# A change to a kernel

A Trainium2 kernel in raw Bass. Each change is traced through the code before it is run; then its result is given, and at the end why.

## The inputs

The reference program's inputs, by name, type and shape:

~~~text
x: float32 [1, 4096, 512]
ctx_1024: float32 [1, 3202, 512]
g_xattn: float32 [1]
g_ffn: float32 [1]
L0_xattn_w_sim: float32 [1536]
L0_xattn_b_sim: float32 [1]
L0_xattn_W_qv: float32 [2048, 512]
L0_xattn_b_qv: float32 [512]
L0_ffn_w_router: float32 [512, 8]
L0_ffn_b_router: float32 [8]
L0_ffn_w1: float32 [8, 512, 2048]
L0_ffn_b1: float32 [8, 2048]
L0_ffn_w2: float32 [8, 2048, 512]
L0_ffn_b2: float32 [8, 512]
~~~

## The kernel

This version passes the check below. Parts that the changes do not touch are left out, as marked.

~~~python
from contextlib import ExitStack
import concourse.bass as bass
from concourse import mybir
ALU = mybir.AluOpType
ACT = mybir.ActivationFunctionType
F32 = mybir.dt.float32
F16 = mybir.dt.float16
I32 = mybir.dt.int32
U32 = mybir.dt.uint32
AX = mybir.AxisListType
RMAX = bass.bass_isa.ReduceOp.max
P = 128
# ... lines 13 to 15 left out
LN_SCALE = 2.0 ** 10
P_SCALE = 2.0 ** 15
# ... lines 18 to 20 left out
NEVER = -1e30
class Steps:
    def __init__(self, eng, sem, call, per, start=0):
        self.eng, self.sem, self.per, self.n = eng, sem, per, 0
        self.base = call * per + start
    def step(self, instruction):
        instruction.then_inc(self.sem, 1)
        self.n += 1
        assert self.n <= self.per
    def wait(self):
        self.eng.wait_ge(self.sem, self.base + self.n)
    def link(self, instruction):
        self.step(instruction)
        self.wait()
# ... lines 35 to 40 left out
def cutter(arena):
    off = [0]
    def take(shape, dtype, at=None):
        n = 1
        for s in shape:
            n *= s
        words = n * (2 if dtype == F16 else 4) // 4
        a = off[0] if at is None else at
        if at is None:
            off[0] += words
        assert a + words <= arena.shape[1], (a + words, arena.shape)
        v = arena[:, a:a + words]
        if dtype != F32:
            v = v.bitcast(dtype)
        names = "abcdef"[:len(shape)]
        if len(shape) > 1:
            v = v.rearrange(f"p ({' '.join(names)}) -> p {' '.join(names)}",
                            **{names[i]: shape[i] for i in range(1, len(shape))})
        return v
    return take, off
class ExpertWeights:
    CH = 8
    SK = 6
    def __init__(self, nc, st, arena, at, w1, b1, w2):
        def sem(name):
            return st.enter_context(nc.semaphore(name))
        self.w1, self.b1, self.w2 = w1, b1, w2
        self.E, self.D, self.F = E, D, F = w1.shape
        self.KD, self.KF = D // P, F // P
        take, _ = cutter(arena[:, at:])
        self.w1s = take([2, self.KD * F], F16)
        self.w2s = None
        self.raw = take([self.KD * F], F32)
# ... lines 74 to 84 left out
    def load(self, sp, e, second):
        D, F, KF = self.D, self.F, self.KF
# ... lines 87 to 145 left out
class MergeOperands:
    def __init__(self, nc, st, arena, at, NB, w_qv, b_qv, g_x, g_f, w_r, b_r, hc):
        def sem(name):
            return st.enter_context(nc.semaphore(name))
        self.w_qv, self.b_qv, self.g_x, self.g_f, self.w_r, self.b_r, self.hc = w_qv, b_qv, g_x, g_f, w_r, b_r, hc
        self.D = D = w_qv.shape[1]
        self.KD = KD = D // P
        self.FT = FT = 3 * KD
        E = w_r.shape[1]
        take, off = cutter(arena)
# ... lines 156 to 164 left out
        take, _ = cutter(arena[:, at:])
# ... lines 166 to 174 left out
        self.w_loaded = [sem(f"w_loaded_{n}") for n in range(4)]
        self.p_loaded, self.mx_done, self.mx_router, self.mx_all, self.prep, self.w_hi, self.w_lo, self.t_done = (
            sem(s) for s in ("p_loaded", "mx_done", "mx_router", "mx_all", "prep", "w_hi", "w_lo", "t_done"))
        self.f_loaded = [sem("f_loaded_0"), sem("f_loaded_1")]
        self.x_loaded = [sem("x2_loaded_0"), sem("x2_loaded_1")]
        self.y_done = sem("y_done")
    def load_block(self, sp, x, feats, b, v):
        rows = bass.ds(b * 256, 256)
        sp.dma_start(self.ft[v].rearrange("p f s k i -> p (f s k i)"),
                     feats[bass.ds(b, 1)].rearrange("o p f c -> (o p) (f c)")).then_inc(self.f_loaded[v], 16)
        sp.dma_start(self.x2[v], x[rows, :].rearrange("(q p) d -> p q d", p=P)).then_inc(self.x_loaded[v], 16)
    def load_small(self, sp):
        sp.dma_start(self.bqb, self.b_qv.partition_broadcast(P)).then_inc(self.p_loaded, 16)
        sp.dma_start(self.brb, self.b_r.partition_broadcast(P)).then_inc(self.p_loaded, 16)
        sp.dma_start(self.gx, self.g_x.partition_broadcast(P)).then_inc(self.p_loaded, 16)
        sp.dma_start(self.gf, self.g_f.partition_broadcast(P)).then_inc(self.p_loaded, 16)
# ... lines 191 to 196 left out
    def sum_part(self, act, n):
        act.wait_ge(self.w_loaded[n], 16)
        size = self.KD * self.D
        act.activation(self.Wt.rearrange("p c s d -> p (c s d)")[:, 0:size],
                       self.W.rearrange("p c d -> p (c d)")[:, n * size:(n + 1) * size], ACT.Abs,
                       accum_out=self.mx[:, n:n + 1]).then_inc(self.mx_done, 1)
# ... lines 203 to 216 left out
        s.link(dve.scalar_tensor_tensor(out=t1[:, 0:1], in0=mx[:, 3:4], scalar=32.0, in1=mx[:, 0:1],
                                        op0=ALU.mult, op1=ALU.add))
        s.link(dve.tensor_scalar(t1[:, 0:1], t1[:, 0:1], 1 / LN_SCALE, TINY, ALU.mult, ALU.max))
        s.link(dve.scalar_tensor_tensor(out=t1[:, 1:2], in0=mx[:, 2:3], scalar=32.0, in1=mx[:, 1:2],
                                        op0=ALU.mult, op1=ALU.max))
        s.link(dve.scalar_tensor_tensor(out=u, in0=t1[:, 1:2], scalar=cinv, in1=t1[:, 0:1],
                                        op0=ALU.mult, op1=ALU.max))
# ... lines 224 to 235 left out
        s.step(dve.scalar_tensor_tensor(out=wrs[:, :, 1, :], in0=wr, scalar=rsc[:, 0:1], in1=wrs[:, :, 0, :],
                                        op0=ALU.mult, op1=ALU.subtract))
# ... lines 238 to 261 left out
    def merge(self, pe, q, out):
        pe.wait_ge(self.f_loaded[0], 16)
        for k in range(self.FT):
            pe.wait_ge(self.w_lo, k + 1)
            for s, r in ((0, 0), (0, 1), (1, 0)):
                mm = pe.matmul(out[:, q, :], self.ft[0][:, k // self.KD, s, k % self.KD, q * P:(q + 1) * P],
                               self.Wt[:, k, r, :], start=(k + s + r == 0), stop=(k == self.FT - 1 and s == 1))
        mm.then_inc(self.y_done, 1)
    def low(self, dve, k):
        dve.wait_ge(self.w_hi, k + 1)
        dve.scalar_tensor_tensor(out=self.Wt[:, k, 1, :], in0=self.W[:, k, :],
                                 scalar=self.sc3[:, k // self.KD:k // self.KD + 1],
                                 in1=self.Wt[:, k, 0, :], op0=ALU.mult, op1=ALU.subtract).then_inc(self.w_lo, 1)
def attention(nc, ps, arena, cst, x, ctx, w_sim, b_sim, feats, rows, hc_out, mg):
    D = x.shape[1]
    KD = D // P
    NI, J = x.shape[0], ctx.shape[0]
    IB = 256
    NB = NI // IB
    QT = IB // P
    JT = -(-J // P)
    NP = JT // 2
    FT = mg.FT
    JR = J - (JT - 1) * P
    AHEAD = 5
# ... lines 287 to 297 stand in the diff
    at = off[0]
    ctxN = take([JT, 2, D], F16)
    raw = take([JT, D], F32, at)
    prob = take([3, 2, 2, IB], F16)
    M = take([2, IB], F32)
    Mc = take([IB], F32)
    Mb = take([2, IB], F32)
    L = take([2, IB], F32)
# ... lines 306 to 318 stand in the diff
    wq = take([2, KD], F32)
    wmx = take([2], F32)
    bound, qp2, qscale = take([1], F32), take([1], F32), take([1], F32)
# ... lines 322 to 335 stand in the diff
    psS_first = ps[:, 0:2, :]
    psA = ps[:, 2:6, 0:IB]
    psT = [ps[:, 2 + h, :].bitcast(F16).rearrange("p (c i) -> p c i", i=P) for h in range(2)]
    psE = ps[:, 6, :].bitcast(F16).rearrange("p (c i) -> p c i", i=P)
    psL = ps[:, 6, 0:IB]
    psC = ps[:, 7, :]
    with ExitStack() as st:
        def sem(name):
            return st.enter_context(nc.semaphore(name))
        const_loaded, made, tail_zero, tail_loaded, setup = (sem(s) for s in (
            "const_loaded", "made", "tail_zero", "tail_loaded", "setup"))
        GROUPS = 5
        GT = (JT - 1) // GROUPS
        assert GT * GROUPS == JT - 1
        ctx_loaded = [sem(f"ctx_loaded_{g}") for g in range(GROUPS)]
        g_step, g_all, q_all = (sem(s) for s in ("g_step", "g_all", "q_all"))
        c_hi, c_lo, c_kept, ct_done, ct_act, ct_dve = (sem(s) for s in (
            "c_hi", "c_lo", "c_kept", "ct_done", "ct_act", "ct_dve"))
        x_loaded, ln_step, ln_sd, ln_hi, ln_t, et_ready, et_out, q_step, q_hi = (sem(s) for s in (
            "x_loaded", "ln_step", "ln_sd", "ln_hi", "ln_t", "et_ready", "et_out", "q_step", "q_hi"))
        qk_done, scores_ready, max_done, sub_done, exp_done, hi_done, p_ready, slot_free, av_done = (
            sem(s) for s in ("qk_done", "scores_ready", "max_done", "sub_done", "exp_done",
                             "hi_done", "p_ready", "slot_free", "av_done"))
# ... lines 359 to 371 stand in the diff
                sp.dma_start(xs, x[bass.ds(b * IB, IB), :].rearrange("(q p) d -> p q d", p=P))\
                    .then_inc(x_loaded, 16)
            def store_e(b):
                sp.wait_ge(et_ready, QT * b + QT)
                sp.dma_start(feats[bass.ds(b, 1), :, 0, :].rearrange("o p c -> (o p) c"),
                             eT[:, bass.ds(b % 2, 1)].rearrange("p o s k i -> p (o s k i)"))\
                    .then_inc(et_out, 16)
                sp.wait_ge(et_out, 16 * b + 16)
            def store_f(c):
                sp.wait_ge(f_lo, KD * c + KD)
                sp.dma_start(feats[bass.ds(c, 1), :, 1:3, :].rearrange("o p f c -> (o p) (f c)"),
# ... lines 383 to 389 stand in the diff
                             ctx[g * GT * P:(g + 1) * GT * P, :].rearrange("(j p) d -> p j d", p=P))\
                    .then_inc(ctx_loaded[g], 16)
                if g == 0:
                    with nc.allow_non_contiguous_dma("two columns of w_sim, once"):
                        for n in (1, 2):
                            sp.dma_start(wcol[:, n - 1, :], w_sim[n * D:(n + 1) * D].rearrange("(k p) -> p k", p=P))\
# ... lines 396 to 412 stand in the diff
                store_e(b)
                store_f(b - 2)
            store_f(NB - 3)
            store_e(NB - 1)
            sp.wait_ge(qk_done, NP * NB)
            mg.load_weights(sp)
            store_f(NB - 2)
            sp.wait_ge(e_step, EK * NB)
            sp.wait_ge(ln_step, LK * NB)
            sp.wait_ge(ln_t, QT * NB)
            mg.load_block(sp, x, feats, 0, 0)
# ... lines 424 to 443 stand in the diff
            pool.partition_all_reduce(wmx, wmx, P, RMAX).then_inc(q_all, 1)
            pool.wait_ge(g_step, 1)
# ... lines 446 to 448 left out
        def _(dve):
            def norm_stats(b):
                s = Steps(dve, ln_step, b, LK)
                dve.wait_ge(x_loaded, 16 * b + 16)
                for q in range(QT):
                    s.step(dve.bn_stats(stats[:, q, :], xs[:, q, :]))
                s.wait()
# ... lines 456 to 458 left out
            def norm(b):
                s = Steps(dve, ln_step, b, LK)
# ... lines 461 to 463 left out
                for q in range(QT):
                    s.step(dve.tensor_scalar(xs[:, q, :], xs[:, q, :], mv[:, q, 0:1], rs[:, q:q + 1],
                                             ALU.subtract, ALU.mult))
            def norm_lo(b):
                s = Steps(dve, ln_step, b, LK)
                s.n = 3 * QT + 1
# ... lines 470 to 481 stand in the diff
                et = eT[:, bass.ds(b % 2, 1)].rearrange("p o s k i -> p (o s) k i")[:, :, :, q * P:(q + 1) * P]
                dve.wait_ge(et_ready, QT * b + q + 1)
                if q:
                    s.wait()
                s.link(dve.tensor_tensor(es, et[:, 0], et[:, 1], ALU.add))
                for k in range(KD):
                    s.step(dve.tensor_scalar(es[:, k, :], es[:, k, :], wq[:, 1, k:k + 1], wq[:, 0, k:k + 1],
                                             ALU.mult, ALU.add))
            def query_lo(b, q):
                s = Steps(dve, q_step, b, QK)
                s.n = q * (KD + 2) + KD + 1
                dve.wait_ge(q_hi, QT * b + q + 1)
                s.step(dve.tensor_tensor(qT[:, 1, :, q * P:(q + 1) * P], es, qT[:, 0, :, q * P:(q + 1) * P],
# ... lines 495 to 499 left out
            def running_max(b, t):
                n = b * NP + t
                dve.wait_ge(scores_ready, n + 3)
                if t == 0:
                    dve.tensor_copy(M, slot_of(n)).then_inc(max_done, 1)
                else:
                    dve.wait_ge(max_done, n)
                    dve.tensor_tensor(M, M, slot_of(n), ALU.max).then_inc(max_done, 1)
            def slot_of(a):
                return S[:, bass.ds(a % SLOTS, 1)].rearrange("p o h i -> p (o h) i")
            def split_pair(t):
                for h in range(2):
                    j = 2 * t + h
                    dve.wait_ge(c_hi, j + 1)
                    dve.scalar_tensor_tensor(out=ch[:, h, 1, :], in0=raw[:, j, :], scalar=gscale[:, 0:1],
                                             in1=ch[:, h, 0, :], op0=ALU.mult, op1=ALU.subtract)\
                       .then_inc(c_lo, 1)
# ... lines 517 to 529 stand in the diff
                dve.scalar_tensor_tensor(out=pr[:, 1], in0=slot_of(a), scalar=P_SCALE, in1=pr[:, 0],
                                         op0=ALU.mult, op1=ALU.subtract).then_inc(p_ready, 1)
                if first:
                    dve.tensor_copy(L, slot_of(a)).then_inc(slot_free, 1)
                else:
                    dve.wait_ge(slot_free, SLOTS + a)
                    dve.tensor_tensor(L, L, slot_of(a), ALU.add).then_inc(slot_free, 1)
            def fold_sums(c):
                dve.wait_ge(slot_free, SLOTS + NP * (c + 1))
                dve.tensor_tensor(Lh, L[:, 0, :], L[:, 1, :], ALU.add).then_inc(l_ready, 1)
            def merge_maxima(c):
                dve.wait_ge(max_done, NP * (c + 1))
                dve.tensor_tensor(Mc, M[:, 0, :], M[:, 1, :], ALU.max).then_inc(merge_done, 1)
            def maxima(c):
                dve.wait_ge(mT_done, c + 1)
# ... lines 545 to 554 stand in the diff
                s.link(dve.reciprocal(R, psL))
                dve.wait_ge(av_done, NP * (c + 1) + 3)
                for k in range(KD):
                    s.step(dve.scalar_tensor_tensor(out=hq[:, k, :], in0=psA[:, k, :], scalar=1 / P_SCALE,
                                                    in1=R, op0=ALU.mult, op1=ALU.mult))
            def products(c, k):
                dve.wait_ge(acc_step, ACK * (c + 1))
                dve.wait_ge(e_step, EK * (c + 1))
                if k >= 2:
                    dve.wait_ge(f_lo, KD * c + k - 1)
                dve.scalar_tensor_tensor(out=ehs[:, k % 2, :], in0=hq[:, k, :], scalar=1 / LN_SCALE / 32,
# ... lines 566 to 578 left out
            def pool_part(c, k):
# ... lines 580 to 582 left out
                if k:
                    s.wait()
# ... lines 585 to 589 left out
            def pool_update(c):
                s = Steps(dve, hc_step, c, HK)
                s.n = 3
                dve.wait_ge(e_step, EK * (c + 1))
# ... lines 594 to 598 left out
            def iteration(b, first=False, last=False, norms=True):
                dve.wait_ge(mb_ready, b)
                a0 = NP * (b - 1)
                subtract(a0)
# ... lines 603 to 606 left out
                subtract(a0 + 1)
                subtract(a0 + 2)
                if not last:
                    running_max(b, 1)
                low_and_sum(a0, True)
                pool_top(b - 1)
                if not last:
# ... lines 614 to 621 stand in the diff
                        running_max(b, t + AHEAD - 1)
                    if not first and t < KD:
                        products(b - 2, t)
# ... lines 625 to 637 left out
                    if not last:
                        if t == 8:
                            merge_maxima(b)
# ... lines 641 to 646 stand in the diff
                            query_lo(b + 1, (t - 10) // 2)
                    if t + 1 == NP:
# ... lines 649 to 655 left out
                            mg.fold_hc(dve)
            dve.sem_inc(slot_free, SLOTS)
# ... lines 658 to 664 stand in the diff
            norm_stats(0)
            s = Steps(dve, setup, 0, 11)
            s.n = 5
            dve.wait_ge(q_all, 1)
            s.link(dve.scalar_tensor_tensor(out=bound, in0=wmx[:, 1:2], scalar=32.0, in1=wmx[:, 0:1],
                                            op0=ALU.mult, op1=ALU.add))
            s.link(dve.tensor_scalar(bound, bound, TINY, None, ALU.max))
            scale_of(s, qscale, qp2, bound)
# ... lines 673 to 679 stand in the diff
                                  apply_absolute_value=True)
                if g == 0:
                    for q in range(QT):
                        query(0, q)
                        query_lo(0, q)
            dve.wait_ge(tail_loaded, 16)
            dve.tensor_reduce(cmax[:, JT - 1:JT], raw[:, JT - 1, :], AX.X, ALU.max,
                              apply_absolute_value=True).then_inc(setup, 1)
            dve.wait_ge(setup, 12)
            s = Steps(dve, g_step, 0, 6)
            s.step(dve.tensor_reduce(gmax, cmax, AX.X, ALU.max))
# ... lines 691 to 694 left out
            s.link(dve.tensor_scalar(sinv, qp2, cinv_g, 2.0 ** -TOP, ALU.mult, ALU.mult))
            split_pair(0)
            for t in range(NP):
                if t + 1 < NP:
# ... lines 699 to 704 left out
                    norm(1)
                if t == 4:
# ... lines 707 to 712 stand in the diff
            query(1, 1)
            query_lo(1, 1)
# ... lines 715 to 719 left out
            for k in range(FT):
                mg.low(dve, k)
# ... lines 722 to 727 left out
        def _(act):
            def split_pair(t):
                for h in range(2):
                    j = 2 * t + h
                    if t:
                        act.wait_ge(ct_done, j + 1)
                        act.wait_ge(c_kept, j - 1)
                    act.activation(ch[:, h, 0, :], raw[:, j, :], ACT.Identity, bias=zero[:, 0:1],
                                   scale=gscale[:, 0:1]).then_inc(c_hi, 1)
# ... lines 737 to 744 left out
            def norm_hi(b):
                for q in range(QT):
                    act.wait_ge(ln_step, LK * b + 2 * QT + 2 + q)
                    act.copy(eh[:, q, 0, :], xs[:, q, :]).then_inc(ln_hi, 1)
            def norm_turned(b, q, old):
                if old and q == 0:
                    act.wait_ge(et_out, 16 * (b - 1))
                    act.wait_ge(e_step, EK * (b - 1))
                et = eT[:, bass.ds(b % 2, 1)].rearrange("p o s k i -> p (o s k) i")
                act.wait_ge(ln_t, QT * b + q + 1)
                act.copy(et[:, :, q * P:(q + 1) * P], psE).then_inc(et_ready, 1)
            def query_hi(b, q, old):
                if old and q == 0:
                    act.wait_ge(qk_done, NP * b)
                act.wait_ge(q_step, QK * b + (KD + 2) * q + KD + 1)
                act.copy(qT[:, 0, :, q * P:(q + 1) * P], es).then_inc(q_hi, 1)
            def scores(b, t):
                n = b * NP + t
                act.wait_ge(qk_done, n + 1)
                act.wait_ge(slot_free, n + 1)
                slot = S[:, bass.ds(n % SLOTS, 1)].rearrange("p o h i -> p (o h) i")
                bank = psS[:, bass.ds(n % 2, 1)].rearrange("p o h i -> p (o h) i")
                if t < NP - 1:
                    act.activation(slot, bank, ACT.Identity, bias=zero[:, 0:1], scale=sinv[:, 0:1])\
# ... lines 769 to 776 stand in the diff
                act.activation(slot, slot, ACT.Exp).then_inc(exp_done, 1)
                act.wait_ge(av_done, a + 1)
                act.wait_ge(exp_done, a + 1)
                act.activation(prob[:, bass.ds(a % 3, 1), 0].rearrange("p o h i -> p (o h) i"), slot,
                               ACT.Copy, scale=P_SCALE).then_inc(hi_done, 1)
            def high_hq(c, k):
                if k == 0:
                    act.wait_ge(acc_step, ACK * (c + 1))
                    act.wait_ge(f_out, 16 * (c + 1))
                act.copy(feat[:, 0, 0, k, :], hq[:, k, :]).then_inc(f_hi, 1)
            def high_eh(c, k):
                act.wait_ge(f_eh, KD * c + k + 1)
                act.copy(feat[:, 1, 0, k, :], ehs[:, k % 2, :]).then_inc(f_hi, 1)
            def keep_maxima(c):
                act.wait_ge(mb_done, c + 1)
                act.copy(Mb, psC.rearrange("p (n i) -> p n i", n=2)).then_inc(mb_ready, 1)
            def iteration(b, first=False, last=False, norms=True):
                a0 = NP * (b - 1)
# ... lines 795 to 805 left out
                act.wait_ge(hc_step, HK * (b - 1) + 3)
                act.activation(rr, top, ACT.Exp, bias=neg[:, 0:1]).then_inc(hc_w, 1)
                act.activation(wrow, Mb[:, 1, :], ACT.Exp, bias=neg[:, 0:1], accum_out=ws).then_inc(hc_w, 1)
                for t in range(NP):
# ... lines 810 to 823 left out
                    if not last and t + AHEAD < NP:
                        scores(b, t + AHEAD)
                    if not last and t == 12:
                        keep_maxima(b)
# ... lines 828 to 834 stand in the diff
                norm_turned(0, q, False)
            for q in range(QT):
                query_hi(0, q, False)
            act.wait_ge(g_step, 6)
            split_pair(0)
            for t in range(NP):
                if t + 1 < NP:
# ... lines 842 to 867 left out
        def _(pe):
            def turn_e(b, q):
# ... lines 870 to 872 left out
                for s in range(2):
                    for k in range(KD):
# ... lines 875 to 881 stand in the diff
                    for s in range(2):
                        for k in range(KD):
                            mm = pe.transpose(psT[h][:, s * KD + k, :], ch[:, h, s, k * P:(k + 1) * P], ident)
                    mm.then_inc(ct_done, 1)
# ... lines 886 to 908 stand in the diff
                pe.matmul(psL, onesf, Lh, start=True, stop=True).then_inc(lsum_done, 1)
            def turn_maxima(c):
                pe.wait_ge(merge_done, c + 1)
                for q in range(QT):
                    mm = pe.transpose(psC[:, q * P:(q + 1) * P], Mc[:, q * P:(q + 1) * P], identf)
# ... lines 914 to 921 stand in the diff
                    spread_maxima(0)
                if not last:
# ... lines 924 to 928 left out
                    for t in range(1, AHEAD):
                        scores(b, t)
# ... lines 931 to 937 stand in the diff
                        scores(b, t + AHEAD)
                    if norms and t in (5, 7):
# ... lines 940 to 945 left out
            pe.sem_inc(av_done, 3)
            pe.sem_inc(ct_done, 2)
# ... lines 948 to 950 left out
            turn_ctx(0)
            for t in range(NP):
# ... lines 953 to 959 stand in the diff
                if t in (5, 6):
                    turn_e(1, t - 5)
# ... lines 962 to 969 left out
def merge_and_route(nc, ps, arena, cst, x, feats, rows, x1_out, mg, ew):
    D = x.shape[1]
    KD = D // P
    NI = x.shape[0]
    IB = 256
    NB, QT = NI // IB, IB // P
    E = ew.E
    CAP = rows.shape[0] // E
    NS = E * CAP
    FT = mg.FT
    ROW = rows.shape[1]
# ... lines 981 to 983 left out
    take, _ = cutter(arena[:, mg.end:EARLY])
# ... lines 985 to 1013 left out
    with ExitStack() as st:
        def sem(name):
            return st.enter_context(nc.semaphore(name))
        made, start = sem("made2"), sem("start")
        f_loaded, x_loaded = mg.f_loaded, mg.x_loaded
        x_stored = [sem("x1_stored_0"), sem("x1_stored_1")]
        y_done = mg.y_done
        y_step, sd_done, hi_done, turned, xt_ready, logits, e_done, r_step, counted = (sem(s) for s in (
            "y_step", "sd_done", "row_hi", "turned", "xt_ready", "logits", "e_done", "r_step",
            "counted"))
        sent, row_free = [[sem(f"{name}_{v}") for v in range(2)] for name in ("sent", "row_free")]
        sp_passed, dve_passed, pool_passed = (sem(f"{e}_passed_2") for e in ("sp", "dve", "pool"))
# ... lines 1026 to 1050 left out
        def _(pool):
            pool.memset(lneps, LN_EPS / LN_SCALE ** 2).then_inc(made, 1)
            pool.memset(trif, 1.0).then_inc(made, 1)
            pool.iota(tok, pattern=[[P, NI // P]], base=0, channel_multiplier=1).then_inc(made, 1)
            pool.iota(iota8, pattern=[[1, E]], base=0, channel_multiplier=0,
                      allow_small_or_imprecise_dtypes=True).then_inc(made, 1)
            pool.wait_ge(made, 4)
            pool.affine_select(out=trif, in_=trif, compare_op=ALU.is_gt, fill=0.0, base=0,
                               pattern=[[1, P]], channel_multiplier=-1).then_inc(made, 1)
            pool.sem_inc(row_free[0], 1)
            pool.sem_inc(row_free[1], 1)
# ... lines 1062 to 1065 left out
            def send(n):
                for v in range(2):
# ... lines 1068 to 1076 left out
                    pool.sem_inc(row_free[v], 1)
# ... lines 1078 to 1205 left out
        def _(act):
# ... lines 1207 to 1221 left out
            def tail(c):
# ... lines 1223 to 1242 left out
        def _(pe):
            def merge(b, v, q, part, old):
                if old and part == 0:
                    pe.wait_ge(y_step, YK * (b - 2) + 2 * q + 2)
                for k in range(part * FT // 2, (part + 1) * FT // 2):
                    for s, r in ((0, 0), (0, 1), (1, 0)):
                        mm = pe.matmul(psY[v][:, q, :], ft[v][:, k // KD, s, k % KD, q * P:(q + 1) * P], Wt[:, k, r, :],
# ... lines 1250 to 1252 left out
            def turn_rows(c, v):
                for q in range(QT):
                    pe.wait_ge(y_step, YK * c + 5 * QT + 2 + q)
                    for s in range(2):
                        for k in range(KD):
                            mm = pe.transpose(psR[q][:, s * KD + k, :],
                                              halves[v][:, q, s * D + k * P:s * D + (k + 1) * P], ident)
                    mm.then_inc(turned, 1)
            def router(c):
                pe.wait_ge(xt_ready, QT * (c + 1))
                for q in range(QT):
                    for k in range(KD):
                        for s, r in ((0, 0), (0, 1), (1, 0)):
                            mm = pe.matmul(psG[:, q, :], xT[:, q, s, k, :], wrs[:, k, r, :],
# ... lines 1267 to 1291 left out
def experts(nc, ps, arena, cst, ew, b2, rows, out):
    E, D, F, KD, KF, CH, SK = ew.E, ew.D, ew.F, ew.KD, ew.KF, ew.CH, ew.SK
    CAP = rows.shape[0] // E
    ST = CAP // P
    HALF = CAP // 2
    ROW = rows.shape[1]
    NT = out.shape[0]
    take, _ = cutter(arena[:, :EARLY])
# ... lines 1300 to 1316 left out
    with ExitStack() as st:
        def sem(name):
            return st.enter_context(nc.semaphore(name))
# ... lines 1320 to 1425 left out
        def _(act):
# ... lines 1427 to 1430 left out
            def layer_1(e):
                for f in range(KF):
# ... lines 1433 to 1438 left out
                    act.activation(h32[f % 2].rearrange("p (h i) -> p h i", h=2), psH[:, f % 2], ACT.Gelu,
                                   bias=b1T[:, bass.ds(n, 1)], scale=inv1[:, 0:1]).then_inc(g_done, 1)
# ... lines 1441 to 1464 left out
        def _(pe):
            def turn(e, t):
# ... lines 1467 to 1470 left out
                for s in range(2):
                    for k in range(KD):
                        mm = pe.transpose(psX[t % 2][:, s * KD + k, :], Xh[:, t, s * D + k * P:s * D + (k + 1) * P], ident)
                mm.then_inc(x_turned, 1)
            def layer_1(e):
                pe.wait_ge(xt_ready, ST * (e + 1))
                pe.wait_ge(s_lo, CH * (2 * e + 1))
                for f in range(KF):
# ... lines 1479 to 1481 left out
                    for k in range(KD):
                        for s, r in ((0, 0), (0, 1), (1, 0)):
                            for h in range(2):
                                mm = pe.matmul(psH[:, f % 2, h, :], w1s[:, s, k * F + f * P:k * F + (f + 1) * P],
# ... lines 1486 to 1488 left out
            def layer_2(e, more=True):
                pe.wait_ge(s_lo, CH * (2 * e + 2))
                for t in range(ST):
# ... lines 1492 to 1496 left out
                    for f in range(KF):
                        if t == 0:
                            pe.wait_ge(h_lo, e * KF + f + 1)
                        for s, r in ((0, 0), (0, 1), (1, 0)):
                            mm = pe.matmul(psO[:, t % 2, :], hT[:, f, s, t * P:(t + 1) * P],
# ... lines 1502 to 1511 left out
def gated_layer(nc, x, ctx, g_x, g_f, w_sim, b_sim, w_qv, b_qv, w_r, b_r, w1, b1, w2, b2, out):
    x, ctx, out = (a.rearrange("o n d -> (o n) d") for a in (x, ctx, out))
    NI, D = x.shape
    E = w_r.shape[1]
    CAP = max(1, int(1.25 * NI / E))
    ROW = D + 4
    with ExitStack() as st:
# ... lines 1519 to 1525 left out
        ps = st.enter_context(nc.psum_tensor("ps", [P, 8, 512], F32))
        feats = nc.dram_tensor("feats", [NI // 256, P, 3, 2048], F16, kind="Internal").ap()
        rows = nc.dram_tensor("rows", [E * CAP, ROW], F32, kind="Internal").ap()
        mg = MergeOperands(nc, st, arena, SMALL, NI // 256, w_qv, b_qv, g_x, g_f, w_r, b_r, hc)
        attention(nc, ps, arena[:, :SMALL], cst, x, ctx, w_sim, b_sim, feats, rows, hc, mg)
        ew = ExpertWeights(nc, st, arena, EARLY, w1, b1, w2)
# ... lines 1532 to 1549 left out
~~~

## The check

Each version is built for the chip and then run in the instruction-level simulator with its race detector on. The run must end, and the outputs must be finite and agree with the reference within bounds. A version can fail by a data race, a semaphore race, a deadlock, NaN or inf, wrong values, a read of memory that it has not written, or a refusal by the build. The simulator fills memory that was never written with NaN and refuses most reads of bytes that still belong to an earlier tile.

## Change 1, to the kernel above

~~~diff
--- before.py
+++ after.py
@@ -287,11 +287,12 @@
     SLOTS = NP + AHEAD
     assert JT == 2 * NP
     take, off = cutter(arena)
-    ctxT = take([2, KD, JT * P], F16)
+    ctxT = take([2, KD, (JT - 1) * P], F16)
     qT = take([2, KD, IB], F16)
     eT = take([2, 2, KD, IB], F16)
     xs = take([QT, D], F32)
     eh = take([QT, 2, D], F16)
+    es = take([KD, P], F32)
     assert off[0] == mg.scores
     S = take([SLOTS, 2, IB], F32)
     assert off[0] >= mg.end
@@ -306,13 +307,17 @@
     Lh = Mc
     R = take([IB], F32)
     wrow = take([IB], F32)
-    dg = take([2, QT, P], F32)
-    es = take([KD, P], F32)
+    tailw = take([2, D], F32)
+    tails, tailT = take([QT, JR], F32), take([QT, P], F32)
+    tailc = take([JR], F32)
     ehs = take([2, IB], F32)
     at = off[0]
     hq = take([KD, IB], F32)
     ch = take([2, 2, D], F16, at)
+    blank = take([rows.shape[1]], F32, off[0] + 1024)
+    tails_in = take([2, D], F32, off[0])
     feat = take([2, 2, KD, IB], F16)
+    w23b = take([2, D], F32, off[0])
     e32 = take([KD, IB], F32)
     w1b = take([D], F32)
     wcol = take([2, KD], F32)
@@ -322,14 +327,13 @@
     ew, ewt = take([NI // P], F32), take([QT], F32)
     cmax = take([JT], F32)
     gmax, gp2, gscale, sinv = (take([1], F32) for _ in range(4))
-    pad, zero = take([1], F32), take([1], F32)
+    zero = take([1], F32)
     bs = take([1], F32)
     stats, mv, sd, rs = take([QT, 6], F32), take([QT, 2], F32), take([QT], F32), take([QT], F32)
     m2 = take([2, QT], F32)
     top, new, neg, rr, ws = (take([1], F32) for _ in range(5))
     hcp = take([KD], F32)
     lneps = take([1], F32)
-    blank = take([rows.shape[1]], F32)
     ident, identf, onesf = cst["ident"], cst["identf"], cst["onesf"]
     hc, wtot, cinv_g = hc_out["hc"], hc_out["wtot"], hc_out["ctx_inv"]
     psS = ps[:, 0:2, :].rearrange("p s (h i) -> p s h i", h=2)
@@ -359,13 +363,16 @@
         merge_done, mT_done, dg_step, mb_done, mb_ready, lsum_done, acc_step = (sem(s) for s in (
             "merge_done", "mT_done", "dg_step", "mb_done", "mb_ready", "lsum_done", "acc_step"))
         rows_blank, l_ready = sem("rows_blank"), sem("l_ready")
+        tail_rows, tail_done, tail_step, tailT_ready = (sem(s) for s in (
+            "tail_rows", "tail_done", "tail_step", "tailT_ready"))
         f_hi, f_eh, f_lo, f_out = (sem(s) for s in ("f_hi", "f_eh", "f_lo", "f_out"))
         hc_step, hc_w, e_step = (sem(s) for s in ("hc_step", "hc_w", "e_step"))
         sp_passed, dve_passed = sem("sp_passed"), sem("dve_passed")
         block = st.enter_context(nc.Block())
         LK = 5 * QT + 2
         QK = QT * (KD + 2)
-        ACK, HK, EK, DK = KD + 1, 5, 2 * KD, 2 * QT + 2
+        ACK, HK, EK, DK = KD + 1, 5, 2 * KD, 2
+        COPIES = (0, 32, 64)
         @block.sync
         def _(sp):
             def load_x(b):
@@ -383,7 +390,6 @@
                              feat.rearrange("p f s k i -> p (f s k i)")).then_inc(f_out, 16)
                 sp.wait_ge(f_out, 16 * c + 32)
                 apart(sp, sp_passed)
-            sp.sem_inc(f_out, 16)
             load_x(0)
             for g in range(GROUPS):
                 sp.dma_start(raw[:, g * GT:(g + 1) * GT, :],
@@ -396,17 +402,23 @@
                                 .then_inc(const_loaded, 16)
                     sp.dma_start(w1b, w_sim[0:D].partition_broadcast(P)).then_inc(const_loaded, 16)
                     sp.dma_start(bs, b_sim.partition_broadcast(P)).then_inc(const_loaded, 16)
+                    sp.dma_start(w23b, w_sim[D:3 * D].rearrange("(n d) -> n d", n=2).partition_broadcast(P))\
+                        .then_inc(tail_rows, 16)
+                    sp.dma_start(tails_in, ctx[(JT - 1) * P:J, :].partition_broadcast(P)).then_inc(tail_rows, 16)
             mg.load_small(sp)
             sp.wait_ge(tail_zero, 1)
-            sp.dma_start(raw[0:JR, JT - 1, :], ctx[(JT - 1) * P:J, :]).then_inc(tail_loaded, 16)
+            for r in COPIES:
+                sp.dma_start(raw[r:r + JR, JT - 1, :], ctx[(JT - 1) * P:J, :]).then_inc(tail_loaded, 16)
             for b in range(2):
                 sp.wait_ge(ln_step, LK * (b + 1))
                 load_x(b + 1)
                 store_e(b)
                 if b == 0:
-                    sp.wait_ge(made, 9)
+                    sp.wait_ge(made, 8)
                     sp.dma_start(rows.rearrange("(t p) c -> p t c", p=P), bcast(blank, rows.shape[0] // P))\
                         .then_inc(rows_blank, 16)
+            sp.wait_ge(rows_blank, 16)
+            sp.sem_inc(f_out, 16)
             with sp.Fori(2, NB - 1) as b:
                 sp.wait_ge(ln_step, LK * (b + 1))
                 load_x(b + 1)
@@ -424,20 +436,18 @@
             sp.wait_ge(slot_free, SLOTS + NP * NB)
             mg.load_block(sp, x, feats, 1, 1)
             store_f(NB - 1)
-            sp.wait_ge(rows_blank, 16)
         @block.gpsimd
         def _(pool):
             pool.memset(raw[:, JT - 1, :], 0.0).then_inc(tail_zero, 1)
             pool.memset(onesf, 1.0).then_inc(made, 1)
             pool.memset(identf, 0.0).then_inc(made, 1)
-            pool.memset(pad, NEVER).then_inc(made, 1)
+            pool.memset(tailT, NEVER).then_inc(made, 1)
             pool.memset(zero, 0.0).then_inc(made, 1)
             pool.memset(lneps, LN_EPS / LN_SCALE ** 2).then_inc(made, 1)
             pool.memset(blank, 0.0).then_inc(made, 1)
             pool.wait_ge(made, 6)
             pool.iota(blank[:, D:D + 1].bitcast(U32), pattern=[[0, 1]], base=NI, channel_multiplier=0)\
                 .then_inc(made, 1)
-            pool.memset(pad[0:JR, :], 0.0).then_inc(made, 1)
             pool.affine_select(out=identf, in_=identf, compare_op=ALU.not_equal, fill=1.0, base=0,
                                pattern=[[-1, P]], channel_multiplier=1).then_inc(made, 1)
             pool.wait_ge(setup, 5)
@@ -470,12 +480,37 @@
                 for q in range(QT):
                     dve.wait_ge(ln_hi, QT * b + q + 1)
                     s.step(dve.tensor_tensor(eh[:, q, 1, :], xs[:, q, :], eh[:, q, 0, :], ALU.subtract))
+                tail_scores(b)
                 for q in range(QT):
                     s.step(dve.tensor_tensor_reduce(out=xs[:, q, :], in0=xs[:, q, :], in1=w1b,
                                                     scale=1 / LN_SCALE, scalar=bs[:, 0:1], op0=ALU.mult,
                                                     op1=ALU.add, accum_out=ewt[:, q:q + 1]))
                 s.wait()
                 s.step(dve.tensor_copy(ew[:, bass.ds(b * QT, QT)], ewt))
+            def tail_weights():
+                dve.wait_ge(tail_rows, 32)
+                s = Steps(dve, tail_done, 0, 2 * JR)
+                for j in range(JR):
+                    s.link(dve.tensor_tensor(tailw[:, j, :], tails_in[:, j, :], w23b[:, 1, :], ALU.mult))
+                    s.link(dve.tensor_tensor_reduce(out=tails_in[:, j, :], in0=tails_in[:, j, :], in1=w23b[:, 0, :],
+                                                    scale=1.0, scalar=0.0, op0=ALU.mult, op1=ALU.add,
+                                                    accum_out=tailc[:, j:j + 1]))
+            def tail_scores(b):
+                s = Steps(dve, tail_step, b, QT * JR + 1)
+                for q in range(QT):
+                    for j in range(JR):
+                        if q or j:
+                            s.wait()
+                        s.step(dve.tensor_tensor_reduce(out=es.rearrange("p k i -> p (k i)"), in0=xs[:, q, :],
+                                                        in1=tailw[:, j, :], scale=1 / LN_SCALE,
+                                                        scalar=tailc[:, j:j + 1], op0=ALU.mult, op1=ALU.add,
+                                                        accum_out=tails[:, q, j:j + 1]))
+            def tail_columns(b):
+                s = Steps(dve, tail_step, b, QT * JR + 1)
+                s.n = QT * JR
+                s.wait()
+                to = tailT.rearrange("p q (r c) -> p q r c", c=32)[:, :, 0:len(COPIES), 0:JR]
+                s.step(dve.tensor_copy(to, tails[:, :, None, :].broadcast_to([P, QT, len(COPIES), JR])))
             def query(b, q):
                 s = Steps(dve, q_step, b, QK)
                 s.n = q * (KD + 2)
@@ -517,13 +552,31 @@
                 for h in range(2):
                     j = 2 * t + h
                     dve.wait_ge(c_lo, j + 1)
-                    dve.tensor_copy(ctxN[:, j], ch[:, h]).then_inc(c_kept, 1)
+                    if j < JT - 1:
+                        dve.tensor_copy(ctxN[:, j], ch[:, h]).then_inc(c_kept, 1)
+                if t == NP - 1:
+                    dve.tensor_copy(ctxN[:, JT - 1, 0, :], ch[:, 1, 0, :]).then_inc(c_kept, 1)
+                    dve.wait_ge(c_kept, JT)
+                    dve.tensor_copy(ctxN[COPIES[1]:COPIES[1] + JR, JT - 1, 0, :],
+                                    ch[COPIES[1]:COPIES[1] + JR, 1, 1, :]).then_inc(c_kept, 1)
+                    return
                 dve.wait_ge(ct_done, 2 * t + 4)
                 dve.tensor_copy(ctxT[:, :, :, (2 * t + 1) * P:(2 * t + 2) * P],
                                 psT[1].rearrange("p (s k) i -> p s k i", s=2)).then_inc(ct_dve, 1)
             def subtract(a):
                 dve.tensor_tensor(slot_of(a), slot_of(a), bcast(Mb[:, 0, :], 2), ALU.subtract)\
                    .then_inc(sub_done, 1)
+            def low_and_sum_last(a):
+                dve.wait_ge(hi_done, a + 1)
+                pr = prob[:, bass.ds(a % 3, 1)].rearrange("p o s h i -> p (o s) h i")
+                slot, low = slot_of(a), slice(COPIES[2], COPIES[2] + JR)
+                dve.scalar_tensor_tensor(out=pr[:, 1, 0, :], in0=slot[:, 0, :], scalar=P_SCALE, in1=pr[:, 0, 0, :],
+                                         op0=ALU.mult, op1=ALU.subtract)
+                dve.scalar_tensor_tensor(out=pr[low, 0, 1, :], in0=slot[low, 1, :], scalar=P_SCALE,
+                                         in1=pr[low, 0, 1, :], op0=ALU.mult, op1=ALU.subtract).then_inc(p_ready, 1)
+                dve.wait_ge(slot_free, SLOTS + a)
+                dve.tensor_tensor(L[:, 0, :], L[:, 0, :], slot[:, 0, :], ALU.add)
+                dve.tensor_tensor(L[0:JR, 1, :], L[0:JR, 1, :], slot[0:JR, 1, :], ALU.add).then_inc(slot_free, 1)
             def low_and_sum(a, first):
                 dve.wait_ge(hi_done, a + 1)
                 pr = prob[:, bass.ds(a % 3, 1)].rearrange("p o s h i -> p (o s) h i")
@@ -545,10 +598,7 @@
                 s = Steps(dve, dg_step, c, DK)
                 s.link(dve.tensor_reduce(m2[:, 0, :], psC[:, 0:IB].rearrange("p (q i) -> p q i", q=QT),
                                          AX.X, ALU.max))
-                s.link(dve.tensor_tensor(m2[:, 1, :], m2[:, 0, :], ew[:, bass.ds(c * QT, QT)], ALU.add))
-                for n in range(2):
-                    for q in range(QT):
-                        s.step(dve.tensor_scalar(dg[:, n, q, :], identf, m2[:, n, q:q + 1], None, ALU.mult))
+                s.step(dve.tensor_tensor(m2[:, 1, :], m2[:, 0, :], ew[:, bass.ds(c * QT, QT)], ALU.add))
             def take_acc(c):
                 s = Steps(dve, acc_step, c, ACK)
                 dve.wait_ge(lsum_done, c + 1)
@@ -614,8 +664,10 @@
                     for t in range(2, AHEAD):
                         running_max(b, t)
                 for t in range(NP):
-                    if t + 1 < NP:
+                    if t + 2 < NP:
                         low_and_sum(a0 + t + 1, False)
+                    elif t + 2 == NP:
+                        low_and_sum_last(a0 + t + 1)
                     if t + 3 < NP:
                         subtract(a0 + t + 3)
                     if not last and 0 < t <= NP - AHEAD:
@@ -641,6 +693,9 @@
                         if t == 10:
                             maxima(b)
                     if norms:
+                        if t == 9:
+                            dve.wait_ge(qk_done, NP * (b + 1))
+                            tail_columns(b + 1)
                         if t in (8, 11):
                             query(b + 1, (t - 8) // 3)
                         if t in (10, 12):
@@ -658,7 +713,7 @@
             dve.memset(top, NEVER).then_inc(setup, 1)
             dve.memset(hc, 0.0).then_inc(setup, 1)
             dve.memset(wtot, 0.0).then_inc(setup, 1)
-            dve.wait_ge(made, 9)
+            dve.wait_ge(made, 8)
             dve.tensor_copy(ident, identf).then_inc(setup, 1)
             dve.wait_ge(const_loaded, 64)
             dve.tensor_reduce(wmx, wcol, AX.X, ALU.max, apply_absolute_value=True).then_inc(setup, 1)
@@ -673,7 +728,9 @@
             s.step(dve.tensor_scalar(wq[:, 0, :], wcol[:, 0, :], qscale[:, 0:1], None, ALU.mult))
             s.link(dve.tensor_scalar(wq[:, 1, :], wcol[:, 1, :], qscale[:, 0:1], 1 / LN_SCALE, ALU.mult, ALU.mult))
             norm(0)
+            tail_weights()
             norm_lo(0)
+            tail_columns(0)
             for g in range(GROUPS):
                 dve.wait_ge(ctx_loaded[g], 16)
                 dve.tensor_reduce(cmax[:, g * GT:(g + 1) * GT], raw[:, g * GT:(g + 1) * GT, :], AX.X, ALU.max,
@@ -707,6 +764,7 @@
                     norm_lo(1)
             query(1, 0)
             running_max(0, NP - 1)
+            tail_columns(1)
             merge_maxima(0)
             query_lo(1, 0)
             maxima(0)
@@ -769,8 +827,7 @@
                        .then_inc(scores_ready, 1)
                 else:
                     act.activation(slot[:, 0, :], bank[:, 0, :], ACT.Identity, bias=zero[:, 0:1], scale=sinv[:, 0:1])
-                    act.activation(slot[:, 1, :], bank[:, 1, :], ACT.Identity, bias=pad[:, 0:1], scale=sinv[:, 0:1])\
-                       .then_inc(scores_ready, 1)
+                    act.copy(slot[:, 1, :], bank[:, 1, :]).then_inc(scores_ready, 1)
             def probabilities(a):
                 slot = S[:, bass.ds(a % SLOTS, 1)].rearrange("p o h i -> p (o h) i")
                 act.wait_ge(sub_done, a + 1)
@@ -828,7 +885,7 @@
                     if last and 4 <= t < 8:
                         mg.sum_part(act, t - 4)
             act.sem_inc(scores_ready, 2)
-            act.wait_ge(made, 9)
+            act.wait_ge(made, 8)
             norm_sd(0)
             norm_hi(0)
             for q in range(QT):
@@ -875,7 +932,7 @@
                         mm = pe.transpose(psE[:, s * KD + k, :], eh[:, q, s, k * P:(k + 1) * P], ident)
                 mm.then_inc(ln_t, 1)
             def turn_ctx(t):
-                for h in range(2):
+                for h in range(2 if t < NP - 1 else 1):
                     pe.wait_ge(c_lo, 2 * t + h + 1)
                     if t:
                         pe.wait_ge((ct_act, ct_dve)[h], t)
@@ -886,23 +943,29 @@
             def scores(b, t):
                 n = b * NP + t
                 pe.wait_ge(scores_ready, n + 1)
-                for h in range(2):
+                for h in range(2 if t < NP - 1 else 1):
                     out = psS[:, bass.ds(n % 2, 1), h, :].rearrange("p o i -> p (o i)")
                     for k in range(KD):
                         for s, r in ((0, 0), (0, 1), (1, 0)):
                             mm = pe.matmul(out, ctxT[:, s, k, (2 * t + h) * P:(2 * t + h + 1) * P], qT[:, r, k, :],
                                            start=(k == 0 and s + r == 0), stop=(k == KD - 1 and s == 1))
+                if t == NP - 1:
+                    pe.wait_ge(tail_step, (QT * JR + 1) * (b + 1))
+                    out = psS[:, bass.ds(n % 2, 1), 1, :].rearrange("p o i -> p (o i)")
+                    for q in range(QT):
+                        mm = pe.matmul(out[:, q * P:(q + 1) * P], tailT[:, q, :], identf, start=True, stop=True)
                 mm.then_inc(qk_done, 1)
             def products(b, t):
                 a = (b - 1) * NP + t
                 pe.wait_ge(p_ready, a + 1)
                 for h in range(2):
+                    tail = t == NP - 1 and h == 1
                     for k in range(KD):
-                        for s, r in ((0, 0), (0, 1), (1, 0)):
+                        for s, r in ((0, 0),) if tail else ((0, 0), (0, 1), (1, 0)):
                             mm = pe.matmul(
                                 psA[:, k, :], ctxN[:, 2 * t + h, s, k * P:(k + 1) * P],
                                 prob[:, bass.ds(a % 3, 1), r, h, :].rearrange("p o i -> p (o i)"),
-                                start=(t + h + s + r == 0), stop=(t == NP - 1 and h == 1 and s == 1))
+                                start=(t + h + s + r == 0), stop=tail)
                 mm.then_inc(av_done, 1)
             def sums(c):
                 pe.wait_ge(l_ready, c + 1)
@@ -914,8 +977,11 @@
                 mm.then_inc(mT_done, 1)
             def spread_maxima(c):
                 pe.wait_ge(dg_step, DK * (c + 1))
-                pe.matmul(psC, onesf, dg.rearrange("p n q i -> p (n q i)"), start=True, stop=True)\
-                  .then_inc(mb_done, 1)
+                for n in range(2):
+                    for q in range(QT):
+                        mm = pe.matmul(psC[:, (n * QT + q) * P:(n * QT + q + 1) * P],
+                                       m2[:, n, q:q + 1].broadcast_to([P, P]), identf, start=True, stop=True)
+                mm.then_inc(mb_done, 1)
             def iteration(b, first=False, last=False, norms=True):
                 if first:
                     turn_maxima(0)
@@ -931,7 +997,7 @@
                 if not first:
                     pe.wait_ge(acc_step, ACK * (b - 1))
                 if first:
-                    pe.wait_ge(c_kept, JT)
+                    pe.wait_ge(c_kept, JT + 1)
                 for t in range(NP):
                     products(b, t)
                     if not last and t + AHEAD < NP:
@@ -953,7 +1019,8 @@
                 if t + 1 < NP:
                     turn_ctx(t + 1)
                 pe.wait_ge(ct_act, t + 1)
-                pe.wait_ge(ct_dve, t + 1)
+                if t + 1 < NP:
+                    pe.wait_ge(ct_dve, t + 1)
                 if t == 0:
                     pe.wait_ge(q_step, QK)
                 scores(0, t)
~~~

### Trace

1. Hunks in order.
- Layout: `ctxT` loses a chunk and `es` moves before `S`. `dg` and `pad` go. `tailw`, `tails`, `tailT` and `tailc` are new. `blank` and `tails_in` overlay `feat`, and `w23b` overlays `e32`.
- Semaphores: four new ones. DK becomes 2 and COPIES = (0, 32, 64).
- SP: the `f_out` seed moves behind `rows_blank`. Two loads go to `tail_rows`, the tail load becomes three DMAs on `tail_loaded`, and `made` is awaited at 8.
- Pool: `tailT` is filled in place of `pad`.
- DVE: `tail_weights`, `tail_scores`, `tail_columns` and `low_and_sum_last` are new, and `split_pair` and `maxima` change.
- ACT: the last score half is a plain copy.
- PE: the last pair turns one chunk, tail scores come from `tailT`, tail products take one term, `spread_maxima` uses broadcast weights, and `c_kept` is awaited at JT + 1.

2. Sizes. `feats` has 2048 columns = 2·KD·256, so KD = 4 and D = 512. `tails_in` [2,D] implies JR = 2. `feat` is 2·2·4·256 fp16 = 2048 words. `tails_in` takes words 0..1023 of it and `blank` (516 words) takes 1024..1539, so they are disjoint. `w23b` is 1024 words, exactly `e32`. `ch` stays inside `hq` (1024 words).

3. Can `feat` be written while `blank` is still being stored? ACT's first write to it waits `f_out, 16 * (c + 1)`, and the seed of 16 now follows `sp.wait_ge(rows_blank, 16)`. `tails_in` is consumed by `tail_weights`, whose links make DVE wait long before any iteration. Closed. `tail_weights` waits 32 on `tail_rows`, which has two DMAs of 16: the full count.

4. `made`: six memsets, one iota and one affine_select give 8. All printed waits changed to 8, and `tailT` is filled before DVE passes 8. Closed.

5. `es` as scratch. `tail_scores` writes its 512 words. Is an earlier reader still active? `query_lo` waits `q_hi`, so ACT has finished reading. `query(b+1,0)` at t = 8 precedes `tail_columns` at t = 9, so does it meet an unfinished write? After `tail_scores`, `norm_lo` issues its two reduces and executes `s.wait()` on `ln_step`. The Trainium skill's PSUM page calls the VectorE queue strict FIFO, so the later increment covers the scratch writes. No fault there.

6. `tailT` reuse. `tail_columns(b+1)` first waits `qk_done, NP * (b + 1)`. DVE's last `running_max(b, NP-1)` comes before it and already depends on those scores. In the prologue, `running_max(0, NP-1)` comes before `tail_columns(1)`. `tail_step` advances 5 per block (4 scores and 1 copy), and PE waits 5·(b+1). Closed.

7. Tail arithmetic. Columns 0–1, 32–33 and 64–65 of `tailT` hold scores and the others hold NEVER, whose exp is 0. The three groups supply high·high, low ctx·high prob and high ctx·low prob. `ctxN` rows 32–33 take the low half, and `low_and_sum_last` turns prob rows 64–65 into low halves. `L` sums only rows 0:JR for h = 1. The formulas agree, provided `raw` rows 32–33 and 64–65 hold the copies.

8. Context turning. JT = 2·NP, so the last turned chunk is 2(NP-1) = JT-2, inside `ctxT`. `ct_done` ends at 2 + 2(NP-1) + 1 = 2·NP + 1, while DVE's last wait is 2(NP-2)+4 = 2·NP. PE skips the last `ct_dve` wait. `c_kept` counts JT-1, then one, then one more: JT + 1. Closed for the printed lines; the ACT lines at 737–744 are left out.

9. `spread_maxima`: `dg_step` gains 2 per block, one from the link and one from the step, matching DK = 2. Weights broadcast from m2 times `identf` give m2[k] at column k in every row. Operands are fp32 SBUF and output is the bank `psC`. Each of four groups covers its own 128 columns as a single start/stop matmul, so bits cleared in the bank do no harm.

10. Now the source of the copies. SP runs `for r in COPIES:` and each trip issues `sp.dma_start(raw[r:r + JR, JT - 1, :], ...).then_inc(tail_loaded, 16)`. No SP wait stands between the trips. Three DMAs are in flight and `tail_loaded` ends at 48. Who waits? The line in DVE setup is outside every hunk and stays `dve.wait_ge(tail_loaded, 16)`. It is followed by `dve.tensor_reduce(cmax[:, JT - 1:JT], raw[:, JT - 1, :], ...)`, which reads all partitions, including 32–33 and 64–65.

11. Could 16 still mean all three landed? No: 16 is one DMA's full increment, and any of the three, or a mixture of their engine completions, can reach it. The Trainium skill's DMA page says DMAs through the same engine and queue are not ordered in completion and warns that two in-flight DMAs sharing one semaphore can satisfy a wait before the data has landed. Does another wait stand between? `dve.wait_ge(setup, 12)` concerns DVE's own increments; `ctx_loaded` concerns other rows and earlier DMAs. No later printed line waits for 32 or 48.

12. Consequence. The wait for 16 does not identify which increment met it, and further increments arrive unordered with it. Behind it the reduce is unordered with two DMA writes. By contrast `const_loaded` is awaited at its full 64, and `tail_rows` at its full 32.

13. Forecast. The `tail_loaded` fault is structural on every schedule: 48 is posted and 16 awaited. Its first manifestation is at the wait itself, which different increments can meet; the data race on `raw` rows follows from the same gap and is the close second. The values may well be right if the small DMAs land early, but the race detector is on. Everything else traced closes.

Verdict before the run: it fails with a semaphore race (chance of passing: 4 in 100).

### Result

The version failed with a semaphore race.

~~~text
SemaphoreRace: DVE (I-290) waits for semaphore $120 tail_loaded >= 16, which can be met by SP (I-70) (incremented it to 16) and also by SP (I-72) (incremented it to 48): on hardware the wait may pass after either.
~~~

## Trying a fix

Steps 10 to 12 found this fault. The message's DVE wait, `tail_loaded >= 16`, is the untouched setup line; SP's increments to 16 (I-70) and to 48 (I-72) belong to the first and last DMA of the `COPIES` loop. The wait must count all three.

~~~diff
--- before.py
+++ after.py
@@ -740,5 +740,5 @@
                         query(0, q)
                         query_lo(0, q)
-            dve.wait_ge(tail_loaded, 16)
+            dve.wait_ge(tail_loaded, 16 * len(COPIES))
             dve.tensor_reduce(cmax[:, JT - 1:JT], raw[:, JT - 1, :], AX.X, ALU.max,
                               apply_absolute_value=True).then_inc(setup, 1)
~~~

The three DMAs post exactly 48, so the wait can pass only after all have landed, and no increment remains uncounted. The reduce and both later reads of `raw` then follow the loads. SP needs only `tail_zero` and earlier loads before issuing them, so no deadlock is expected. The remaining risk is a second fault in the tail scores, the `es` scratch, the overlays or a left-out line, since the run stopped early; the printed counts for these close. Chance of passing: 86 in 100.

The patched version passed the check.

The pass confirms that a wait for `16 * len(COPIES)`, the 48 that the loop posts, removes the message and that no second fault shows in the simulator; the patched version was not run on a chip. The patch cures the fault and gives up no part of the change: the three DMAs still run together, and DVE waits only for rows that it reads.

## Why change 1 failed

The deciding rule comes from the message, and the Trainium skill's DMA page gives the reason: DMAs in flight together complete in no fixed order, and engine completions of several DMAs that share a semaphore can fill a count before one of them has fully landed. Before the change the same wait was sound, because a single DMA of 16 fed `tail_loaded`. A chip would be exposed too, since the reduce could read `raw` rows whose DMA is still in flight; stale rows there are possible, but no chip run shows them.

The trace in hindsight. The forecast was right. Steps 10 and 11 decided it, and they hold. Recounted, the other totals hold too: `made` 8, `c_kept` JT + 1, `ct_done` 2·NP + 1, `tail_step` 5 per block, DK 2. Step 4 says that all printed waits on `made` changed to 8; that is true of the waits for 9 only, as `pool.wait_ge(made, 6)` stays and counts the six memsets. Step 8 leaned on left-out ACT lines, as it says. Step 12 counts too few writes: as step 11 notes, engine completions of all three DMAs can add up to 16, so after that wait none of the three is sure to have landed. The data race named in step 13 springs from the same gap, and the patched version, which waits for 48, does not have it. Its pass also settles the doubts about `es`, `blank` and `tailT`, for the simulator only.

To carry over. When a change multiplies the DMAs that increment one semaphore, look up every wait on that semaphore, also outside the diff, and check that it counts every DMA whose data is read behind it. An increment that the wait does not count is safe if it is ordered after the wait or after the increments that the wait counts; for DMAs in flight together, as here, the wait must ask for the full new total.
